# A change to a kernel

A Trainium2 kernel in raw Bass. Each change is traced through the code before it is run; then its result is given, and at the end why.

## The inputs

The reference program's inputs, by name, type and shape:

~~~text
x: float32 [8, 1024, 512]
ctx_1024: float32 [8, 1601, 512]
mask_SxS2_bk0: bool [1024, 1601]
g_xattn: float32 [1]
g_ffn: float32 [1]
L0_xattn_Wq: float32 [512, 512]
L0_xattn_bq: float32 [512]
L0_xattn_Wk: float32 [512, 512]
L0_xattn_bk: float32 [512]
L0_xattn_Wv: float32 [512, 512]
L0_xattn_bv: float32 [512]
L0_ffn_w_router: float32 [512]
L0_ffn_W1: float32 [512, 2048]
L0_ffn_b1: float32 [2048]
L0_ffn_W2: float32 [2048, 512]
L0_ffn_b2: float32 [512]
~~~

## The kernel

This version passes the check below. Parts that the changes do not touch are left out, as marked.

~~~python
from contextlib import ExitStack
import concourse.bass as bass
from concourse import mybir
F32 = mybir.dt.float32
F16 = mybir.dt.float16
U8 = mybir.dt.uint8
I32 = mybir.dt.int32
U32 = mybir.dt.uint32
ALU = mybir.AluOpType
ACT = mybir.ActivationFunctionType
AX = mybir.AxisListType
P = 128
BANK = 512
EPS = 1e-5
S_LN = 2.0 ** 2
S_A = 2.0 ** 4
S_W = 2.0 ** 8
S_Q = S_LN * S_A
S_CTX = 2.0 ** 4
S_P = 2.0 ** 12
S_OUT = 2.0 ** -2
S_G = 2.0 ** 6
# ... lines 23 to 32 left out
def share_banks(steps, banks, is_split):
    uses = {b: 0 for b in banks}
    splits = {b: 0 for b in banks}
    dealt = []
    for k, step in enumerate(steps):
        b = banks[k % len(banks)]
        uses[b] += 1
        splits[b] += is_split(step)
        dealt.append((step, b, uses[b], splits[b]))
    return {step: Bank(b, n, uses[b], m, splits[b]) for step, b, n, m in dealt}
def wait_apart(eng, sem, value, passed):
    eng.wait_ge(sem, value)
    eng.sem_inc(passed, 1)
def flamingo_gated_layer(nc, x, ctx_in, mask, g_xattn, g_ffn, Wq, bq, Wk, bk, Wv, bv, w_router, W1, b1, W2, b2, out):
    B, S, D = x.shape
    K = ctx_in.shape[1]
    F = W1.shape[1]
    TOP = S // 2
    DC = D // P
    QT = S // P
    HALF = S // 2
    KB = (K + P - 1) // P
    TAIL = KB - 1
# ... lines 56 to 63 left out
    K_EXP = 1.0 / (D ** 0.5) / (S_Q * S_CTX)
    h2_rows = nc.dram_tensor("h2_rows", [B * S, D], F32, kind="Internal").ap()
    slot_table = nc.dram_tensor("slot_table", [B * TOP, 2], F32, kind="Internal").ap()
    out_rows = out.rearrange("b s d -> (b s) d")
    with ExitStack() as whole:
# ... lines 69 to 84 left out
        tanh_f = keep("tanh_f", [P, 1], F32)
# ... lines 86 to 90 left out
        waits_passed = sem("waits_passed")
        with ExitStack() as part:
            def sb(name, shape, dt):
                return part.enter_context(nc.sbuf_tensor(name, shape, dt))
# ... lines 95 to 124 left out
            with nc.Block() as block:
# ... lines 126 to 142 left out
                def _(act):
                    with nc.allow_non_contiguous_dma(reason="a few hundred bias values, once"):
# ... lines 145 to 152 left out
                    nc.scalar.activation(tanh_f[:], gf_col[:], ACT.Tanh).then_inc(s_tanh, 1)
                    act.wait_ge(s_wv, 16)
                    nc.scalar.activation(wv_hi[:], wv_in[:], ACT.Copy, scale=S_W).then_inc(s_hi, 1)
                    for c in range(DC):
                        act.wait_ge(s_mm, c + 1)
                        nc.scalar.activation(a_hi[:, c, :], ps[c][:], ACT.Copy, scale=S_A).then_inc(s_hi, 1)
                    act.wait_ge(s_mm, DC + 2)
                    nc.scalar.activation(r_hi[:], ps[5][:, 0:DC], ACT.Copy, scale=S_W).then_inc(s_hi, 1)
                    act.wait_ge(s_mask, 16)
                    nc.scalar.activation(unseen[:], mask_in[:], ACT.Copy, scale=-1.0, bias=1.0).then_inc(s_hi, 1)
# ... lines 163 to 190 left out
                def _(dve):
# ... lines 192 to 200 left out
                    nc.vector.scalar_tensor_tensor(out=wv_lo[:], in0=wv_in[:], scalar=S_W, in1=wv_hi[:],
                                                   op0=ALU.mult, op1=ALU.subtract).then_inc(s_lo, 1)
                    for c in range(DC):
                        dve.wait_ge(s_hi, c + 2)
                        nc.vector.scalar_tensor_tensor(out=a_lo[:, c, :], in0=ps[c][:], scalar=S_A,
                                                       in1=a_hi[:, c, :], op0=ALU.mult,
                                                       op1=ALU.subtract).then_inc(s_lo, 1)
                    dve.wait_ge(s_mm, DC + 1)
                    nc.vector.tensor_scalar(q_bias[:], ps[4][:, 0:DC], S_Q, None, ALU.mult).then_inc(s_lo, 1)
                    dve.wait_ge(s_hi, DC + 2)
                    nc.vector.scalar_tensor_tensor(out=r_lo[:], in0=ps[5][:, 0:DC], scalar=S_W, in1=r_hi[:],
                                                   op0=ALU.mult, op1=ALU.subtract).then_inc(s_lo, 1)
                    dve.wait_ge(s_mm, DC + 3)
                    nc.vector.tensor_scalar(r_bias[:], ps[6][:, 0:1], S_Q * S_CTX, None,
                                            ALU.mult).then_inc(s_lo, 1)
                    dve.wait_ge(s_tanh, 2)
                    nc.vector.tensor_scalar(tanh_x[:], tanh_gx[:], 1.0 / (S_OUT * S_W), None,
                                            ALU.mult).then_inc(s_lo, 1)
                    nc.vector.tensor_scalar(bv_row[:], bv_in[:], tanh_gx[:], None, ALU.mult).then_inc(s_lo, 1)
# ... lines 220 to 223 left out
        with ExitStack() as part:
            def sb(name, shape, dt):
                return part.enter_context(nc.sbuf_tensor(name, shape, dt))
            def psem(name):
                return part.enter_context(nc.semaphore(name))
            x_in = [sb(f"x_in{s}", [P, D], F32) for s in range(2)]
            x_res = [sb(f"x_res{s}", [P, D], F32) for s in range(4)]
            h2 = [sb(f"h2_{s}", [P, D], F32) for s in range(2)]
            hT_hi = sb("hT_hi", [P, DC, S], F16)
            hT_lo = sb("hT_lo", [P, DC, S], F16)
            qT_hi = sb("qT_hi", [P, DC, S], F16)
            qT_lo = sb("qT_lo", [P, DC, S], F16)
            prob = [sb(f"prob{s}", [P, K], F32) for s in range(2)]
            pT_hi = sb("pT_hi", [P, KB, S], F16)
            pT_lo = sb("pT_lo", [P, KB, S], F16)
            c_in = [sb(f"c_in{s}", [P, D], F32) for s in range(4)]
            c_hi = sb("c_hi", [P, KB, D], F16)
            c_lo = sb("c_lo", [P, KB, D], F16)
            cT_hi = sb("cT_hi", [P, DC, K + 1], F16)
            cT_lo = sb("cT_lo", [P, DC, K + 1], F16)
            st1 = [sb(f"st1_{s}", [P, 6], F32) for s in range(2)]
            mv1 = [sb(f"mv1_{s}", [P, 2], F32) for s in range(2)]
            rs1 = [sb(f"rs1_{s}", [P, 1], F32) for s in range(2)]
# ... lines 247 to 252 stand in the diff
            rmax = [sb(f"rmax_{s}", [P, 1], F32) for s in range(2)]
            smax = [sb(f"smax_{s}", [P, 1], F32) for s in range(2)]
            shift = [sb(f"shift{s}", [P, 1], F32) for s in range(2)]
            rsum = [sb(f"rsum_{s}", [P, 1], F32) for s in range(2)]
            rinv = [sb(f"rinv_{s}", [P, 1], F32) for s in range(2)]
            o_scale = sb("o_scale", [P, QT], F32)
            junk = sb("junk", [P, D], F16)
            router8 = sb("router8", [P, QT], F32)
            full = [psem(f"bank_full{k}") for k in range(8)]
            hi_out = [psem(f"bank_hi_out{k}") for k in range(8)]
# ... lines 263 to 266 left out
            h2_stored = [psem(f"h2_stored{s}") for s in range(2)]
# ... lines 268 to 274 left out
            chunk_max = psem("chunk_max")
            row_max = psem("row_max")
            held_max = psem("held_max")
            shift_ready = psem("shift_ready")
            probs_ready = psem("probs_ready")
            row_sum = psem("row_sum")
            row_inv = psem("row_inv")
            scale_ready = psem("scale_ready")
            xbias_ready = psem("xbias_ready")
            ln2_stats = psem("ln2_stats")
# ... lines 285 to 290 stand in the diff
            r_kept = psem("router_kept")
            presets = psem("presets")
            def early_first():
                steps = [("stats", 0), ("stats", 1)]
                for t in range(QT):
# ... lines 296 to 302 stand in the diff
                    t = 4 * h
                    return ([("OT", h, 0)] + e * [("norm", t)] + [("OT", h, 1)]
# ... lines 305 to 311 stand in the diff
                        steps.append(("PT", t - 1))
                steps += e * [("stats", 0), ("stats", 1)]
                steps += contexts(0) + [("PT", QT - 1)] + e * [("norm", 3)] + [("O", 0)] + e * [("hT", 3)]
                for t in range(1, 4):
# ... lines 316 to 330 stand in the diff
                    if s[0] in ("S", "PT"):
                        out_ += [s + (c,) for c in range(NCH + 1)]
                    elif s[0] in ("Q", "R", "OT", "O"):
# ... lines 334 to 340 stand in the diff
                return b * QT + t + 1
            def is_drained(eng, step, b):
                g = at[step]
                eng.wait_ge(drained[g.index], g.use(b) + 1)
            def is_full(eng, step, b):
                g = at[step]
                eng.wait_ge(full[g.index], g.use(b))
            def is_free(eng, step, b):
                g = at[step]
                eng.wait_ge(drained[g.index], g.use(b))
# ... lines 351 to 369 left out
            def blocks_of(c):
                return range(c * CB, (c + 1) * CB) if c < NCH else range(TAIL, KB)
# ... lines 372 to 378 left out
            with nc.Block() as block:
                @block.sync
                def _(sp):
# ... lines 382 to 385 left out
                    def load_c(b, j, used):
                        rows = P if j < TAIL else TW
                        def slot_free():
                            if not isinstance(used, int) or used > 0:
                                sp.wait_ge(c_used[j % 4], used)
                        def load():
                            slot_free()
                            sp.dma_start(c_in[j % 4][0:rows, :], ctx_in[bass.ds(b, 1), j * P:j * P + rows, :]
                                         .rearrange("o p d -> p (o d)")).then_inc(c_loaded[j % 4], 16)
                        if j == TAIL:
                            load()
                        else:
                            with sp.If(seen[j // CB] > 0):
                                load()
                            with sp.Else():
                                slot_free()
                                sp.sem_inc(c_loaded[j % 4], 16)
                    def load_xres(b, t):
                        sp.wait_ge(y_stored[t % 4], 16 * (QT // 4 * b + t // 4 + 1))
                        sp.dma_start(x_res[t % 4][:], x[bass.ds(b, 1), t * P:(t + 1) * P, :]
                                     .rearrange("o p d -> p (o d)")).then_inc(xres_loaded[t % 4], 16)
                    def early_step(b, s):
# ... lines 408 to 416 stand in the diff
                        for j in range(4):
                            load_c(b, j, 0)
# ... lines 419 to 425 stand in the diff
                                load_x(b + 1, t)
                            for j in range(4):
                                load_c(b + 1, j, c_uses[j] * (b + 1))
# ... lines 429 to 435 stand in the diff
                                sp.wait_ge(h2_ready, turn(b, t))
                                sp.dma_start(h2_rows[bass.ds(b * S + t * P, P), :],
                                             h2[t % 2][:]).then_inc(h2_stored[t % 2], 16)
                                sp.wait_ge(y_ready, turn(b, t))
                                sp.dma_start(out_rows[bass.ds(b * S + t * P, P), :],
                                             x_res[t % 4][:]).then_inc(y_stored[t % 4], 16)
                                if t + 4 < QT:
                                    load_xres(b, t + 4)
                    over_batches(sp, early, main)
                    for s in range(4):
                        sp.wait_ge(y_stored[s], 16 * (QT // 4 * B + 1))
                    for s in range(2):
                        sp.wait_ge(h2_stored[s], 16 * (QT // 2 * B + 1))
                @block.gpsimd
                def _(pool):
# ... lines 451 to 453 left out
                    for s in range(4):
                        pool.sem_inc(y_stored[s], 16)
                    for s in range(2):
                        pool.sem_inc(h2_stored[s], 16)
                    def rstd(b, t, mv, rs, moments, eps_in, ready):
                        wait_apart(pool, moments, turn(b, t), waits_passed)
                        nc.gpsimd.tensor_scalar(rs[:], mv[:, 1:2], EPS, None, ALU.add).then_inc(eps_in, 1)
                        pool.wait_ge(eps_in, turn(b, t))
                        nc.gpsimd.tensor_tensor(rs[:], rs[:], minus_half[:], ALU.pow).then_inc(ready, 1)
                    def step(b, s):
                        if s[0] == "stats":
                            t = s[1]
                            rstd(b, t, mv1[t % 2], rs1[t % 2], ln1_moments, ln1_eps, ln1_rstd)
                    def early(b):
                        for s in early_first():
                            step(b, s)
                    def main(b, steps):
                        for s in steps:
                            if s[0] == "O":
                                t = s[1]
                                pool.wait_ge(xres_loaded[t % 4], 16 * (QT // 4 * b + t // 4 + 1))
# ... lines 475 to 480 stand in the diff
                @block.tensor
                def _(pe):
                    seen = [pe.value_load(seen_flags[0:1, c:c + 1], min_val=0, max_val=1) for c in range(NCH + 1)]
                    def products(dst, pairs, start=True, stop=True):
                        n = 3 * len(pairs)
                        k = 0
                        for sh, sl, mh, ml in pairs:
                            for st, mo in ((sh, mh), (sh, ml), (sl, mh)):
                                last = pe.matmul(dst, st, mo, start=start and k == 0,
# ... lines 490 to 492 left out
                    def Q(b, s):
                        _, h, c = s
                        g = at[s]
                        is_drained(pe, ("hT", 4 * h + 3), b)
# ... lines 497 to 501 left out
                    def R(b, s):
# ... lines 503 to 517 left out
                    def pass_on(b, s, c):
                        is_free(pe, s + (c,), b)
                        pe.sem_inc(full[at[s + (c,)].index], 1)
                    def S_(b, s):
                        t = s[1]
                        if t == 0:
                            pe.wait_ge(c_used[TAIL % 4], c_uses[TAIL % 4] * (b + 1))
                        if t % 4 == 0:
                            is_drained(pe, ("Q", t // 4, DC - 1), b)
# ... lines 527 to 541 left out
                    def PT(b, s):
                        pe.wait_ge(probs_ready, turn(b, s[1]))
# ... lines 544 to 550 left out
                    def OT(b, s):
                        _, h, c = s
                        g = at[s]
                        if c == 0:
                            is_drained(pe, ("PT", 4 * h + 3, NCH), b)
# ... lines 556 to 568 left out
                    def O(b, s):
                        t = s[1]
                        g = at[s]
                        if t % 4 == 0:
                            is_drained(pe, ("OT", t // 4, DC - 1), b)
# ... lines 574 to 577 left out
                    def hT(b, s):
                        t = s[1]
                        g = at[s]
                        pe.wait_ge(h_ready, turn(b, t))
# ... lines 582 to 593 left out
                        return last
                    def ctx(b, s):
                        j = s[1]
                        g = at[s]
                        pe.wait_ge(c_loaded[j % 4], 16 * (c_uses[j % 4] * b + j // 4 + 1))
                        is_free(pe, s, b)
                        if j == TAIL:
                            ctx_turned(s).then_inc(full[g.index], 1)
                        else:
                            with pe.If(seen[j // CB] > 0):
# ... lines 604 to 611 stand in the diff
                                does_early[s[0]](b, s)
                    def main(b, steps):
                        for s in steps:
                            if s[0] in does:
                                does[s[0]](b, s)
                            elif s[0] in does_early:
                                does_early[s[0]](b + 1, s)
                    over_batches(pe, early, main)
                @block.scalar
                def _(act):
                    seen = [act.value_load(seen_flags[0:1, c:c + 1], min_val=0, max_val=1) for c in range(NCH + 1)]
                    act.wait_ge(presets, 4)
                    def Q(b, s):
# ... lines 625 to 627 left out
                        nc.scalar.activation(qT_hi[:, c, h * HALF:(h + 1) * HALF], ps[g.index][:], ACT.Identity,
                                             bias=q_bias[:, c:c + 1]).then_inc(hi_out[g.index], 1)
                    def S_(b, s):
                        t = s[1]
                        def exp(c):
                            act.wait_ge(shift_ready, turn(b, t))
                            return nc.scalar.activation(prob[t % 2][:, cols(c)], prob[t % 2][:, cols(c)], ACT.Exp,
                                                        bias=shift[t % 2][:], scale=K_EXP,
# ... lines 636 to 638 left out
                    def PT(b, s):
                        t = s[1]
                        q = slice(t * P, (t + 1) * P)
                        def taken(c):
                            g = at[s + (c,)]
                            is_full(act, s + (c,), b)
                            nc.scalar.activation(pT_hi[:, c * CB:(c + 1) * CB, q],
                                                 ps[g.index][:, 0:CW].rearrange("p (j q) -> p j q", j=CB),
                                                 ACT.Copy, scale=S_P).then_inc(hi_out[g.index], 1)
                        def passed(c):
                            is_full(act, s + (c,), b)
                            act.sem_inc(hi_out[at[s + (c,)].index], 1)
                        over_chunks(act, seen, taken, passed)
                        g = at[s + (NCH,)]
                        is_full(act, s + (NCH,), b)
                        nc.scalar.activation(pT_hi[0:TW, TAIL, q], ps[g.index][0:TW, 0:P],
                                             ACT.Copy, scale=S_P).then_inc(hi_out[g.index], 1)
                    def OT(b, s):
                        _, h, c = s
                        g = at[s]
# ... lines 659 to 664 stand in the diff
                        is_full(act, s, b)
                        nc.scalar.activation(hT_hi[:, :, t * P:(t + 1) * P],
                                             ps[g.index][:].rearrange("p (c q) -> p c q", c=DC),
                                             ACT.Copy, scale=S_LN).then_inc(hi_out[g.index], 1)
                    def ctx(b, s):
                        j = s[1]
                        g = at[s]
                        w = P if j < TAIL else TW
                        def arrived():
                            act.wait_ge(c_loaded[j % 4], 16 * (c_uses[j % 4] * b + j // 4 + 1))
                            is_full(act, s, b)
                        def split():
                            arrived()
                            nc.scalar.activation(cT_hi[:, :, j * P:j * P + w],
                                                 ps[g.index][:].rearrange("p (c k) -> p c k", c=DC)[:, :, 0:w],
                                                 ACT.Copy, scale=S_CTX)
                            nc.scalar.activation(c_hi[0:w, j, :], c_in[j % 4][0:w, :], ACT.Copy,
                                                 scale=S_CTX).then_inc(hi_out[g.index], 1)
                        if j == TAIL:
                            split()
                        else:
                            with act.If(seen[j // CB] > 0):
                                split()
# ... lines 688 to 695 stand in the diff
                                does_early[s[0]](b, s)
                    def main(b, steps):
                        for k, s in enumerate(steps):
                            if s[0] == "S" and steps[k + 1][0] == "PT":
                                PT(b, steps[k + 1])
                                S_(b, s)
                            elif s[0] == "PT" and steps[k - 1][0] == "S":
                                continue
                            elif s[0] in does:
                                does[s[0]](b, s)
                            elif s[0] in does_early:
                                does_early[s[0]](b + 1, s)
                    over_batches(act, early, main)
                @block.vector
                def _(dve):
# ... lines 711 to 716 stand in the diff
                                                              op0=ALU.mult, op1=ALU.subtract)
                    def Q(b, s):
                        _, h, c = s
                        g = at[s]
                        q = slice(h * HALF, (h + 1) * HALF)
                        hi_is_out(dve, s, b)
                        nc.vector.scalar_tensor_tensor(out=qT_lo[:, c, q], in0=ps[g.index][:],
                                                       scalar=q_bias[:, c:c + 1], in1=qT_hi[:, c, q], op0=ALU.add,
                                                       op1=ALU.subtract).then_inc(drained[g.index], 1)
                    def R(b, s):
                        g = at[s]
                        is_full(dve, s, b)
                        nc.vector.tensor_scalar(r_all[:], ps[g.index][:, 0:QT], S_A * S_CTX / S_W, r_bias[:],
                                                ALU.mult, ALU.add).then_inc(drained[g.index], 1)
                    def S_(b, s):
                        t = s[1]
                        def masked(c, w):
                            g = at[s + (c,)]
                            return nc.vector.scalar_tensor_tensor(
                                out=prob[t % 2][:, cols(c)], in0=unseen[:, t, cols(c)], scalar=MASKED,
                                in1=ps[g.index][:, 0:w], op0=ALU.mult, op1=ALU.add)
# ... lines 738 to 745 left out
                        def passed(c):
                            is_full(dve, s + (c,), b)
                            dve.sem_inc(drained[at[s + (c,)].index], 1)
# ... lines 749 to 752 left out
                        dve.wait_ge(chunk_max, turn(b, t))
                        nc.vector.tensor_reduce(rmax[t % 2][:], cmax[t % 2][:], AX.X, ALU.max).then_inc(row_max, 1)
                        dve.wait_ge(row_max, turn(b, t))
                        if t == 0:
                            is_drained(dve, ("R",), b)
                        nc.vector.tensor_scalar(smax[t % 2][:], rmax[t % 2][:], FLOOR, r_all[:, t:t + 1], ALU.max,
                                                ALU.add).then_inc(held_max, 1)
                        dve.wait_ge(held_max, turn(b, t))
                        nc.vector.tensor_scalar(shift[t % 2][:], smax[t % 2][:], r_all[:, t:t + 1], -K_EXP, ALU.subtract,
                                                ALU.mult).then_inc(shift_ready, 1)
                    def PT(b, s):
# ... lines 764 to 771 left out
                        def passed(c):
                            hi_is_out(dve, s + (c,), b)
                            dve.sem_inc(drained[at[s + (c,)].index], 1)
# ... lines 775 to 779 left out
                        nc.vector.tensor_reduce(rsum[t % 2][:], csum[t % 2][:], AX.X, ALU.add).then_inc(row_sum, 1)
                        dve.wait_ge(row_sum, turn(b, t))
                        nc.vector.reciprocal(rinv[t % 2][:], rsum[t % 2][:]).then_inc(row_inv, 1)
                        dve.wait_ge(row_inv, turn(b, t))
                        nc.vector.tensor_scalar(o_scale[:, t:t + 1], rinv[t % 2][:], tanh_x[:], None,
                                                ALU.mult).then_inc(scale_ready, 1)
                    def OT(b, s):
# ... lines 787 to 790 left out
                        lo_half(qT_lo[:, c, q], ps[g.index][:], S_OUT / (S_P * S_CTX),
                                qT_hi[:, c, q]).then_inc(drained[g.index], 1)
                    def O(b, s):
                        t = s[1]
                        g = at[s]
                        xr = x_res[t % 4]
                        is_full(dve, s, b)
                        dve.wait_ge(xbias_ready, turn(b, t))
                        dve.wait_ge(scale_ready, turn(b, t))
                        nc.vector.scalar_tensor_tensor(out=xr[:], in0=ps[g.index][:], scalar=o_scale[:, t:t + 1],
                                                       in1=xr[:], op0=ALU.mult,
                                                       op1=ALU.add).then_inc(drained[g.index], 1)
                        is_drained(dve, s, b)
                        nc.vector.bn_stats(st2[t % 2][:], xr[:]).then_inc(ln2_stats, 1)
                        wait_apart(dve, ln2_stats, turn(b, t), waits_passed)
# ... lines 806 to 826 stand in the diff
                        dve.wait_ge(x_loaded[t % 2], 16 * (QT // 2 * b + t // 2 + 1))
                        nc.vector.bn_stats(st1[t % 2][:], x_in[t % 2][:]).then_inc(ln1_stats, 1)
                        wait_apart(dve, ln1_stats, turn(b, t), waits_passed)
                        nc.vector.bn_aggr(mv1[t % 2][:], st1[t % 2][:]).then_inc(ln1_moments, 1)
                    def norm(b, s):
                        t = s[1]
                        dve.wait_ge(ln1_rstd, turn(b, t))
                        nc.vector.tensor_scalar(x_in[t % 2][:], x_in[t % 2][:], mv1[t % 2][:, 0:1], rs1[t % 2][:],
                                                ALU.subtract, ALU.mult).then_inc(h_ready, 1)
                    def hT(b, s):
# ... lines 837 to 842 left out
                    def ctx(b, s):
# ... lines 844 to 846 left out
                        def arrived():
                            dve.wait_ge(c_loaded[j % 4], 16 * (c_uses[j % 4] * b + j // 4 + 1))
# ... lines 849 to 852 left out
                                    ps[g.index][:].rearrange("p (c k) -> p c k", c=DC)[:, :, 0:w], S_CTX,
                                    cT_hi[:, :, j * P:j * P + w]).then_inc(drained[g.index], 1)
                            lo_half(c_lo[0:w, j, :], c_in[j % 4][0:w, :], S_CTX,
                                    c_hi[0:w, j, :]).then_inc(c_used[j % 4], 1)
                        if j == TAIL:
                            split()
                        else:
                            with dve.If(seen[j // CB] > 0):
                                split()
                            with dve.Else():
# ... lines 863 to 870 stand in the diff
                    def main(b, steps):
                        for s in steps:
                            if s[0] in does:
                                does[s[0]](b, s)
                            else:
                                does_early[s[0]](b + 1, s)
                    over_batches(dve, early, main)
        with ExitStack() as part:
            def sb(name, shape, dt):
                return part.enter_context(nc.sbuf_tensor(name, shape, dt))
            def psem(name):
                return part.enter_context(nc.semaphore(name))
# ... lines 883 to 901 left out
            r_line = sb("r_line", [P, S], F32)
            cmp_junk = [sb(f"cmp_junk{s}", [P, S + P], F16) for s in range(2)]
# ... lines 904 to 948 left out
            def ffn_steps(prepare):
                steps = [("selT", s) for s in range(ST)]
                extra = {}
                if prepare:
                    extra = {1: [("line", 0), ("line", 1)], FT - 4: [("pick",)]}
                    for t in range(QT):
                        extra.setdefault(2 + t, []).append(("rank", t))
                    extra[1 + QT] = extra[1 + QT] + [("slots",)]
                for f in range(FT + 2):
                    if f < FT:
                        steps.append(("up", f))
                    if f == 0:
                        steps.append(("now",))
                    if f >= 2:
                        steps.append(("down", f - 2))
                    steps += extra.get(f, [])
                return steps + [("upd", s) for s in range(ST)]
            at = share_banks([s for s in ffn_steps(False) if s[0] in ("selT", "up")], [0, 1, 2],
                             lambda s: s[0] == "selT")
            at.update(share_banks([("line", 0), ("line", 1)], [7], lambda s: False))
            at.update({("upd", s): Bank(3 + s, 1, 1, 0, 0) for s in range(ST)})
# ... lines 970 to 985 left out
            with nc.Block() as block:
                @block.sync
                def _(sp):
                    sp.dma_start(b2_row[:], b2.partition_broadcast(P)).then_inc(small_loaded, 16)
                    with nc.allow_non_contiguous_dma(reason="two thousand bias values, once"):
# ... lines 991 to 1007 left out
                def _(pool):
# ... lines 1009 to 1017 left out
                    pool.sem_inc(adds_done, 1)
                    def fill_table(b):
                        wait_apart(pool, entry_ready, b + 1, waits_passed)
                        wait_apart(pool, slots_ready, b + 1, waits_passed)
# ... lines 1022 to 1025 left out
                    def gather(b):
                        wait_apart(pool, rows_ready, b + 1, waits_passed)
                        for s in range(ST):
                            pool.indirect_dma_start(sel[s][:], None, h2_rows,
                                                    bass.IndirectOffsetOnAxis(ap=row_next[:, s:s + 1], axis=0),
                                                    bounds_check=B * S - 1,
                                                    oob_is_err=True).then_inc(gathered, 16)
                    def main(b, steps):
                        for s in steps:
# ... lines 1035 to 1038 left out
                            if s[0] == "upd":
                                k = s[1]
                                wait_apart(pool, upd_ready, ST * b + k + 1, waits_passed)
                                pool.indirect_dma_start(out_rows,
                                                        bass.IndirectOffsetOnAxis(ap=row_now[:, k:k + 1], axis=0),
                                                        upd[k][:], None, bounds_check=B * S - 1, oob_is_err=True,
                                                        compute_op=ALU.add).then_inc(upd_added, 16)
                        pool.wait_ge(upd_added, 16 * ST * (b + 1))
                        pool.sem_inc(adds_done, 1)
# ... lines 1048 to 1110 left out
                def _(act):
                    nc.scalar.activation(e_neg[:], router[:], ACT.Exp, scale=-1.0).then_inc(sig_step, 1)
                    for n in range(NW):
                        act.wait_ge(w_loaded[n % NSLOT], 16 * (n // NSLOT + 1))
                        dst = w1_hi[:, n % DC, (n // DC) * D:(n // DC + 1) * D] if n < NW1 else w2_hi[:, n - NW1, :]
                        nc.scalar.activation(dst, w_in[n % NSLOT][:], ACT.Copy, scale=S_W).then_inc(w_hi_done, 1)
                    act.wait_ge(small_loaded, 32)
                    def main(b, steps):
                        for s in steps:
                            if s[0] == "selT":
                                g = at[s]
                                is_full(act, s, b)
                                nc.scalar.activation(selT_hi[:, :, s[1] * P:(s[1] + 1) * P],
                                                     ps[g.index][:].rearrange("p (c q) -> p c q", c=DC),
                                                     ACT.Copy, scale=S_LN).then_inc(hi_out[g.index], 1)
                            if s[0] == "up":
# ... lines 1127 to 1130 left out
                                nc.scalar.activation(act_f[f % 2][:], ps[g.index][:], ACT.Gelu_apprx_tanh,
                                                     bias=b1_col[:, f:f + 1],
                                                     scale=1.0 / (S_LN * S_W)).then_inc(drained[g.index], 1)
                                is_drained(act, s, b)
                                nc.scalar.activation(act_hi[f % 3][:], act_f[f % 2][:], ACT.Copy,
                                                     scale=S_G).then_inc(act_hi_done, 1)
                    over_batches(act, main)
                @block.vector
                def _(dve):
                    for k in range(8):
                        dve.sem_inc(drained[k], 1)
                    dve.sem_inc(act_ready, 2)
                    def take_scores(b):
# ... lines 1144 to 1146 left out
                        nc.vector.tensor_scalar(entry[:, :, 0], tok_iota[:], row_base[:], None,
                                                ALU.add)
                        nc.vector.tensor_copy(entry[:, :, 1], weight[:, bass.ds(b * QT, QT)]).then_inc(entry_ready, 1)
                        nc.vector.tensor_scalar(row_base[:], row_base[:], float(S), None, ALU.add).then_inc(bases, 1)
# ... lines 1151 to 1156 left out
                    def rank_tile(b, s):
# ... lines 1158 to 1162 left out
                        if t > 0:
                            nc.vector.tensor_scalar(junk[:, 0:t * P], r_line[:, 0:t * P], me, None, ALU.is_ge,
                                                    ALU.add, accum_out=counts[:, t, 0:1])
                        nc.vector.tensor_scalar(junk[:, t * P:S], r_line[:, t * P:S], me, None, ALU.is_gt,
                                                ALU.add, accum_out=counts[:, t, 1:2])
                        nc.vector.scalar_tensor_tensor(out=junk[:, S:S + P], in0=r_line[:, t * P:(t + 1) * P],
                                                       scalar=me, in1=below[:], op0=ALU.is_equal, op1=ALU.mult,
                                                       accum_out=counts[:, t, 2:3]).then_inc(counted, 1)
                    def slots(b):
                        dve.wait_ge(counted, QT * (b + 1))
                        nc.vector.tensor_reduce(rank[:], counts[:], AX.X, ALU.add).then_inc(ranked, 1)
                        dve.wait_ge(ranked, b + 1)
                        nc.vector.tensor_scalar(far[:], rank[:], float(TOP), FAR, ALU.is_ge,
                                                ALU.mult).then_inc(far_ready, 1)
                        dve.wait_ge(far_ready, b + 1)
                        nc.vector.scalar_tensor_tensor(out=slot_f[:], in0=rank[:], scalar=slot_base[:], in1=far[:],
                                                       op0=ALU.add, op1=ALU.add).then_inc(slotf_ready, 1)
                        dve.wait_ge(slotf_ready, b + 1)
                        nc.vector.tensor_copy(slot[:], slot_f[:]).then_inc(slots_ready, 1)
                        nc.vector.tensor_scalar(slot_base[:], slot_base[:], float(TOP), None,
                                                ALU.add).then_inc(bases, 1)
# ... lines 1184 to 1189 left out
                    nc.vector.tensor_scalar(e_one[:], e_neg[:], 1.0, None, ALU.add).then_inc(sig_step, 1)
# ... lines 1191 to 1193 left out
                    nc.vector.tensor_scalar(weight[:], sig[:], tanh_f[:], None, ALU.mult).then_inc(weight_ready, 1)
# ... lines 1195 to 1198 left out
                    for n in range(NW):
# ... lines 1200 to 1209 left out
                        nc.vector.scalar_tensor_tensor(out=lo, in0=w_in[n % NSLOT][:], scalar=S_W, in1=hi, op0=ALU.mult,
                                                       op1=ALU.subtract).then_inc(w_lo_done, 1)
                    pick(0)
                    dve.wait_ge(small_loaded, 32)
                    def main(b, steps):
                        for s in steps:
                            if s[0] == "selT":
# ... lines 1217 to 1219 left out
                                nc.vector.scalar_tensor_tensor(
                                    out=selT_lo[:, :, q], in0=ps[g.index][:].rearrange("p (c q) -> p c q", c=DC),
                                    scalar=S_LN, in1=selT_hi[:, :, q], op0=ALU.mult,
                                    op1=ALU.subtract).then_inc(drained[g.index], 1)
# ... lines 1224 to 1229 left out
                            elif s[0] == "up":
                                f = s[1]
                                dve.wait_ge(act_hi_done, FT * b + f + 1)
                                nc.vector.scalar_tensor_tensor(out=act_lo[f % 3][:], in0=act_f[f % 2][:], scalar=S_G,
                                                               in1=act_hi[f % 3][:], op0=ALU.mult,
                                                               op1=ALU.subtract).then_inc(act_ready, 1)
# ... lines 1236 to 1243 left out
                            elif s[0] == "upd":
# ... lines 1245 to 1247 left out
                                nc.vector.scalar_tensor_tensor(out=upd[k][:], in0=ps[g.index][:],
                                                               scalar=1.0 / (S_G * S_W), in1=b2_row[:], op0=ALU.mult,
                                                               op1=ALU.add).then_inc(drained[g.index], 1)
                                is_drained(dve, s, b)
                                nc.vector.tensor_scalar(upd[k][:], upd[k][:], weight_now[:, k:k + 1], None,
                                                        ALU.mult).then_inc(upd_ready, 1)
# ... lines 1254 to 1258 left out
def kernel(**inputs):
# ... lines 1260 to 1265 left out
    for name in _INS:
        a = _np.ascontiguousarray(inputs[name])
        arrays[f"in_{name}_dram"] = a
        args.append(nc.dram_tensor(f"in_{name}_dram", a.shape, _mybir.dt.from_np(a.dtype), kind="ExternalInput").ap())
    for i, (shape, dtype) in enumerate(_OUTS):
        dt = _mybir.dt.from_np(_np.dtype(dtype))
        args.append(nc.dram_tensor(f"out_{i}_dram", shape, dt, kind="ExternalOutput").ap())
# ... lines 1273 to 1275 left out
~~~

## The check

Each version is built for the chip and then run in the instruction-level simulator with its race detector on. The run must end, and the outputs must be finite and agree with the reference within bounds. A version can fail by a data race, a semaphore race, a deadlock, NaN or inf, wrong values, a read of memory that it has not written, or a refusal by the build. The simulator fills memory that was never written with NaN and refuses most reads of bytes that still belong to an earlier tile.

## Change 1, to the kernel above

~~~diff
--- before.py
+++ after.py
@@ -247,6 +247,9 @@
             st2 = [sb(f"st2_{s}", [P, 6], F32) for s in range(2)]
             mv2 = [sb(f"mv2_{s}", [P, 2], F32) for s in range(2)]
             rs2 = [sb(f"rs2_{s}", [P, 1], F32) for s in range(2)]
+            shift2 = [sb(f"shift2_{s}", [P, 1], F32) for s in range(2)]
+            y_mul = [sb(f"y_mul{s}", [P, 1], F32) for s in range(2)]
+            y_add = [sb(f"y_add{s}", [P, 1], F32) for s in range(2)]
             r_all = sb("r_all", [P, QT], F32)
             cmax = [sb(f"cmax{s}", [P, NCH + 1], F32) for s in range(2)]
             csum = [sb(f"csum{s}", [P, NCH + 1], F32) for s in range(2)]
@@ -285,6 +288,8 @@
             ln2_moments = psem("ln2_moments")
             ln2_eps = psem("ln2_eps")
             ln2_rstd = psem("ln2_rstd")
+            ln2_shift = psem("ln2_shift")
+            y_affine = psem("y_affine")
             h2_ready = psem("h2_ready")
             y_ready = psem("y_ready")
             r_done = psem("router_tile_done")
@@ -296,7 +301,7 @@
                     steps += [("norm", t), ("hT", t)]
                     if t + 2 < QT:
                         steps.append(("stats", t + 2))
-                return steps + [("ctx", j) for j in range(KB)]
+                return steps
             def main_steps(prepare):
                 e = prepare
                 def contexts(h):
@@ -305,7 +310,13 @@
                             + e * [("hT", t), ("norm", t + 1)] + [("OT", h, 2)]
                             + e * [("stats", t + 2), ("hT", t + 1)] + [("OT", h, 3)]
                             + e * [("norm", t + 2), ("stats", t + 3), ("hT", t + 2)])
-                steps = [("Q", h, c) for h in range(2) for c in range(DC)] + [("R",)]
+                steps, left = [], KB
+                for k in range(2 * DC):
+                    steps.append(("Q", k // DC, k % DC))
+                    n = -(-left // (2 * DC - k))
+                    steps += [("ctx", j) for j in range(KB - left, KB - left + n)]
+                    left -= n
+                steps.append(("R",))
                 for t in range(QT):
                     steps.append(("S", t))
                     if t > 0:
@@ -316,15 +327,11 @@
                     steps += [("O", t), ("Y", t - 1)] + e * (t > 1) * [("stats", t + 2)]
                 steps += contexts(1)
                 steps += e * [("norm", 7)] + [("Y", 3)] + e * [("hT", 7)]
-                blocks = list(range(KB)) if e else []
                 for t in range(4, QT):
-                    steps += [("ctx", j) for j in blocks[:3]]
-                    blocks = blocks[3:]
                     steps.append(("O", t))
                     if t > 4:
                         steps.append(("Y", t - 1))
-                steps += [("ctx", j) for j in blocks] + [("Y", QT - 1)]
-                return steps
+                return steps + [("Y", QT - 1)]
             def groups_main():
                 out_ = []
                 for s in main_steps(False):
@@ -334,7 +341,7 @@
                         out_.append(s)
                 return out_
             at = share_banks(groups_main(), [0, 1, 2, 3, 4, 5], lambda s: s[0] in ("Q", "PT", "OT"))
-            at.update(share_banks([s for s in early_first() if s[0] in ("hT", "ctx")], [6, 7],
+            at.update(share_banks([s for s in early_first() if s[0] == "hT"] + [("ctx", j) for j in range(KB)], [6, 7],
                                   lambda s: True))
             c_uses = [len(range(s, KB, 4)) for s in range(4)]
             def turn(b, t):
@@ -408,9 +415,6 @@
                         if s[0] == "hT" and s[1] + 2 < QT:
                             is_drained(sp, s, b)
                             load_x(b, s[1] + 2)
-                        if s[0] == "ctx" and s[1] + 4 < KB:
-                            j = s[1]
-                            load_c(b, j + 4, c_uses[j % 4] * b + j // 4 + 1)
                     def early(b):
                         for t in range(2):
                             load_x(b, t)
@@ -419,7 +423,9 @@
                         for s in early_first():
                             early_step(b, s)
                     def main(b, steps):
-                        prepare = ("ctx", 0) in steps
+                        prepare = ("hT", 0) in steps
+                        for j in range(4, KB):
+                            load_c(b, j, c_uses[j % 4] * b + j // 4)
                         if prepare:
                             is_full(sp, ("Q", 0, 0), b)
                             for t in range(2):
@@ -429,7 +435,7 @@
                         for t in range(4):
                             load_xres(b, t)
                         for s in steps:
-                            if s[0] in ("hT", "ctx"):
+                            if s[0] == "hT":
                                 early_step(b + 1, s)
                             if s[0] == "Y":
                                 t = s[1]
@@ -475,6 +481,14 @@
                                 nc.gpsimd.tensor_tensor(x_res[t % 4][:], x_res[t % 4][:], bv_row[:],
                                                         ALU.add).then_inc(xbias_ready, 1)
                                 rstd(b, t, mv2[t % 2], rs2[t % 2], ln2_moments, ln2_eps, ln2_rstd)
+                                wait_apart(pool, ln2_rstd, turn(b, t), waits_passed)
+                                nc.gpsimd.tensor_scalar(shift2[t % 2][:], mv2[t % 2][:, 0:1], rs2[t % 2][:], -1.0,
+                                                        ALU.mult, ALU.mult).then_inc(ln2_shift, 1)
+                                nc.gpsimd.tensor_scalar(y_mul[t % 2][:], rs2[t % 2][:], tanh_f[:], 1.0, ALU.mult,
+                                                        ALU.add)
+                                wait_apart(pool, ln2_shift, turn(b, t), waits_passed)
+                                nc.gpsimd.tensor_scalar(y_add[t % 2][:], shift2[t % 2][:], tanh_f[:], None,
+                                                        ALU.mult).then_inc(y_affine, 1)
                             else:
                                 step(b + 1, s)
                     over_batches(pool, early, main)
@@ -604,8 +618,8 @@
                                 ctx_turned(s).then_inc(full[g.index], 1)
                             with pe.Else():
                                 pe.sem_inc(full[g.index], 1)
-                    does = {"Q": Q, "R": R, "S": S_, "PT": PT, "OT": OT, "O": O}
-                    does_early = {"hT": hT, "ctx": ctx}
+                    does = {"Q": Q, "R": R, "S": S_, "PT": PT, "OT": OT, "O": O, "ctx": ctx}
+                    does_early = {"hT": hT}
                     def early(b):
                         for s in early_first():
                             if s[0] in does_early:
@@ -659,6 +673,17 @@
                         is_full(act, s, b)
                         nc.scalar.activation(qT_hi[:, c, h * HALF:(h + 1) * HALF], ps[g.index][:], ACT.Copy,
                                              scale=S_OUT / (S_P * S_CTX)).then_inc(hi_out[g.index], 1)
+                    def Y(b, s):
+                        t = s[1]
+                        xr = x_res[t % 4]
+                        act.wait_ge(y_affine, turn(b, t))
+                        act.wait_ge(h2_stored[t % 2], 16 * (QT // 2 * b + t // 2 + 1))
+                        act.wait_ge(r_done, turn(b, t))
+                        nc.scalar.activation(h2[t % 2][:], xr[:], ACT.Identity, bias=shift2[t % 2][:],
+                                             scale=rs2[t % 2][:]).then_inc(h2_ready, 1)
+                        act.wait_ge(h2_ready, turn(b, t))
+                        nc.scalar.activation(xr[:], xr[:], ACT.Identity, bias=y_add[t % 2][:],
+                                             scale=y_mul[t % 2][:]).then_inc(y_ready, 1)
                     def hT(b, s):
                         t = s[1]
                         g = at[s]
@@ -688,8 +713,8 @@
                             with act.Else():
                                 arrived()
                                 act.sem_inc(hi_out[g.index], 1)
-                    does = {"Q": Q, "S": S_, "PT": PT, "OT": OT}
-                    does_early = {"hT": hT, "ctx": ctx}
+                    does = {"Q": Q, "S": S_, "PT": PT, "OT": OT, "Y": Y, "ctx": ctx}
+                    does_early = {"hT": hT}
                     def early(b):
                         for s in early_first():
                             if s[0] in does_early:
@@ -711,6 +736,7 @@
                     seen = [dve.value_load(seen_flags[0:1, c:c + 1], min_val=0, max_val=1) for c in range(NCH + 1)]
                     for k in range(8):
                         dve.sem_inc(drained[k], 1)
+                    dve.sem_inc(r_done, 2)
                     dve.wait_ge(presets, 4)
                     def lo_half(dst, src, scale, hi):
                         return nc.vector.scalar_tensor_tensor(out=dst, in0=src, scalar=scale, in1=hi,
@@ -806,21 +832,14 @@
                         nc.vector.bn_aggr(mv2[t % 2][:], st2[t % 2][:]).then_inc(ln2_moments, 1)
                     def Y(b, s):
                         t = s[1]
-                        xr = x_res[t % 4]
-                        dve.wait_ge(ln2_rstd, turn(b, t))
-                        dve.wait_ge(h2_stored[t % 2], 16 * (QT // 2 * b + t // 2 + 1))
-                        nc.vector.tensor_scalar(h2[t % 2][:], xr[:], mv2[t % 2][:, 0:1], rs2[t % 2][:],
-                                                ALU.subtract, ALU.mult).then_inc(h2_ready, 1)
                         dve.wait_ge(h2_ready, turn(b, t))
-                        nc.vector.scalar_tensor_tensor(out=xr[:], in0=h2[t % 2][:], scalar=tanh_f[:], in1=xr[:],
-                                                       op0=ALU.mult, op1=ALU.add).then_inc(y_ready, 1)
                         if t > 0:
-                            dve.wait_ge(r_done, turn(b, t - 1))
+                            dve.wait_ge(r_done, turn(b, t - 1) + 2)
                         nc.vector.scalar_tensor_tensor(out=junk[:], in0=h2[t % 2][:], scalar=1.0, in1=router_row[:],
                                                        op0=ALU.mult, op1=ALU.mult,
                                                        accum_out=router8[:, t:t + 1]).then_inc(r_done, 1)
                         if t == QT - 1:
-                            dve.wait_ge(r_done, turn(b, t))
+                            dve.wait_ge(r_done, turn(b, t) + 2)
                             nc.vector.tensor_copy(router[:, bass.ds(b * QT, QT)], router8[:]).then_inc(r_kept, 1)
                     def stats(b, s):
                         t = s[1]
@@ -863,8 +882,8 @@
                                 arrived()
                                 dve.sem_inc(drained[g.index], 1)
                                 dve.sem_inc(c_used[j % 4], 1)
-                    does = {"Q": Q, "R": R, "S": S_, "PT": PT, "OT": OT, "O": O, "Y": Y}
-                    does_early = {"stats": stats, "norm": norm, "hT": hT, "ctx": ctx}
+                    does = {"Q": Q, "R": R, "S": S_, "PT": PT, "OT": OT, "O": O, "Y": Y, "ctx": ctx}
+                    does_early = {"stats": stats, "norm": norm, "hT": hT}
                     def early(b):
                         for s in early_first():
                             does_early[s[0]](b, s)
~~~

### Trace

1. Hunks in order.
- 247: adds shift2, y_mul, y_add, each two slots of [P,1] fp32.
- 285: adds semaphores ln2_shift, y_affine.
- 296, 305, 316: "ctx" leaves early_first and the tail of main_steps. It is now dealt among the eight Q steps at the head of main.
- 334: banks 6 and 7 are still dealt hT first, then ctx 0..KB-1.
- 408, 419, 429: SP loads c_in blocks 4..KB-1 at the head of main(b). prepare is tested by ("hT", 0).
- 475: Pool, after rstd, computes shift2, y_mul, y_add and raises y_affine.
- 604, 688, 863: ctx moves from does_early to does, so it runs with b instead of b+1.
- 659: ACT gains Y, which writes h2, then x_res.
- 711: DVE pre-raises r_done by 2.
- 806: DVE's Y keeps only the router dot product and the final copy, with r_done waits raised by 2.

2. Do banks 6 and 7 still count correctly? The deal is hT 0..7, then ctx 0..KB-1. Execution is hT(0) in early, ctx(0) at the head of main(0), hT(1) later in main(0), ctx(1) at the head of main(1). Per batch that is hT then ctx, the dealt order, on PE, ACT and DVE alike. The counts agree.

3. Can the new ctx place overwrite cT_hi or c_hi while PE still reads batch b-1? ACT's split waits `is_full(act, s, b)`, raised by PE's ctx, which PE issues after its S and OT of b-1. The Trainium skill's TensorE page says matmuls start and complete in program order, so the old reads are over. DVE's halves follow ACT through hi_out. Before S, `pe.wait_ge(c_used[TAIL % 4], c_uses[TAIL % 4] * (b + 1))` stands at t = 0, after all ctx steps of the same batch. That holds.

4. Are the c_in loads numbered right? The old call for j+4 passed c_uses*b + j//4 + 1. The new one for j passes c_uses*b + j//4. For j = 4, b = 0 both give 1, for j = 8 both give 2. Blocks 0..3 of b+1 wait c_uses[j]*(b+1), the whole of batch b.

5. Can SP hang at the head of main? load_c(b, 4) needs ctx 0 done by DVE, which needs Q(0,0) and block 0. Blocks 0..3 come from early, or from main(b-1). Q needs hT of b, whose x loads SP issued earlier. Nothing ahead of the last ctx needs the x or x_res loads that SP issues afterwards. No cycle there.

6. Y's round trip: ACT Y(t) needs y_affine t (Pool, after DVE O(t)), h2_stored, and r_done turn(b,t). With 2 preset, r_done >= 8b+t+1 means 8b+t-1 dot products, that is up to t-2, the last reader of h2[t%2]. At t = 0 and 1 of b = 0 the preset alone meets values 1 and 2. At b = 1, t = 0 it needs 9, so 7 dots, up to t = 6 of batch 0: correct. DVE's own turn(b, t-1) + 2 counts dot t-1. DVE Y(t) waits h2_ready from ACT, and ACT never waits for a later DVE step. No hang, and the semaphore's increments all come from DVE in order.

7. Values: h2 = rs*x - mean*rs is the normalisation. y = x*(rs*tanh_f + 1) - mean*rs*tanh_f equals x + tanh_f*h2. The formulas match the old code.

8. Operand legality: ACTIVATE takes scale and bias as [128,1] pointers, as the ScalarE page says. Pool's operands are all SBUF, fp32. tanh_f is written in part one and kept. Every new [P,1] buffer is written by Pool before ACT's first read through y_affine. y_mul carries no increment, but y_add follows it on the same Pool queue. The GPSIMD cores are each strict FIFO and work on the same partitions in both, so y_affine covers it.

9. On ACT itself, `act.wait_ge(h2_ready, turn(b, t))` separates the read of xr by the first activation from its overwrite by the second. xr was written by DVE O(t), which precedes ln2_moments, Pool and y_affine. Closed by that chain.

10. Now reuse of the two-slot scalars: what stops Pool at O(t) from overwriting the slot that ACT's Y(t-2) reads? Take t = 2, slot 0, b = 0. Pool at O(2) waits xres_loaded[2] >= 16, raised by a load issued before the steps loop; then `wait_apart(pool, moments, turn(b, t), waits_passed)` for ln2_moments >= 3, then only its own ln2_eps, ln2_rstd, ln2_shift.

11. ln2_moments 3 comes from DVE's O(2). DVE order here is O1, Y0, O2, since main_steps writes `steps += [("O", t), ("Y", t - 1)]`. DVE's Y(0) waits `dve.wait_ge(h2_ready, turn(b, t))`, value 1. That increment belongs to ACT's first activation, which reads shift2[0] and rs2[0]. So the overwrites of rs2[0] and shift2[0] are ordered.

12. ACT's second activation reads `bias=y_add[t % 2][:]` and `scale=y_mul[t % 2][:]` and raises y_ready. Who waits on y_ready? In the printed lines only SP, before storing x_res. Does SP's store reach Pool by t = 2? The store raises y_stored[0], which gates load_xres(b, 4), which gates Pool at O(4), not at O(2).

13. Other paths from ACT's second activation of Y(0) to Pool at O(2): DVE's O(2) also waits full of its bank (PE), xbias_ready (Pool), scale_ready (DVE) and its own drained. PE's O(2) has the OT wait only at t % 4 == 0, and its bank was last used six dealt groups earlier, ahead of Y(0). Between Y0 and O2 the step list holds no ACT step at all, hT(3) having come before O1. So no path exists: `tensor_scalar(y_mul[t % 2][:], ...)` for t = 2, and y_add after it, can overwrite slot 0 while ACT still reads it.

14. The same at other trips. t = 3 against Y(1): likewise open. t = 4 against Y(2): ACT's OT(1,·) follows Y(2) and O(4) needs OT drained, so it is ordered. t = 6 against Y(4): xres_loaded for 6 covers only Y(2)'s store, so it is open; t = 7 against Y(5) too. The old code had all of Y's moment reads on DVE ahead of O(t), so ln2_moments ordered them; the second ACT read has lost that protection.

15. Would it also damage values? On typical timing ACT's second activation starts right after the first, while DVE still has the dot product, the O combine, bn_stats and bn_aggr to do, and Pool several instructions more. Wrong numbers are unlikely in the run; the accesses are nonetheless unordered.

16. Weighing: bank counts, loads, r_done offsets and algebra hold. The one fault found is the write-after-read on y_mul and y_add between Pool's O(t) and ACT's second activation of Y(t-2), first at t = 2. It is unordered on every schedule, so the race detector is expected to report it first. The forecast is a data race.

Verdict before the run: it fails with a data race (chance of passing: 10 in 100).

### Result

The version failed with a data race.

~~~text
RaceCondition: Single-core race (core 0)
WRITE(y_mul0) without proper synchronization with prior op READ(y_mul0) which is Activation instruction #81, but this WRITE is only synchronized with Activation instructions through #80.
Prior Instruction I-7512 : ACT Activation wait:S[h2_ready]>=R[Activation_tmp_6671] out=[dt.float32@x_res0_set:[[512, 128], [1, 512]]] in=[dt.float32@x_res0_set:[[512, 128], [1, 512]], dt.float32@y_add0_set:[[1, 128], [1, 1]], dt.float32@y_mul0_set:[[1, 128], [1, 1]], 0] func=ActivationFunctionType.Identity  update:S[y_ready]++1
Current Instruction I-1068 :  PL TensorScalarPtr out=[dt.float32@y_mul0_set:[[1, 128], [1, 1]]] in=[dt.float32@rs2_0_set:[[1, 128], [1, 1]], dt.float32@tanh_f_set:[[1, 128], [1, 1]], 1] op0=AluOpType.mult reverse0=False op1=AluOpType.add reverse1=False apply_transpose=False is_tensor_scalar_addr=False is_scalar_tensor_tensor=False is_tensor_tensor_scan=False negate_second_output=False 
~~~

## Trying a fix

Step 13 found it. The WRITE of `y_mul0` is Pool's at O(2); READ #81 is ACT's second activation of Y(0), which raises `y_ready`, while synchronization reaches only #80. Pool must wait for that count from t = 2, which also covers `y_add` and t = 5 without preparation.

~~~diff
--- before.py
+++ after.py
@@ -485,4 +485,6 @@
                                 nc.gpsimd.tensor_scalar(shift2[t % 2][:], mv2[t % 2][:, 0:1], rs2[t % 2][:], -1.0,
                                                         ALU.mult, ALU.mult).then_inc(ln2_shift, 1)
+                                if t > 1:
+                                    pool.wait_ge(y_ready, turn(b, t - 2))
                                 nc.gpsimd.tensor_scalar(y_mul[t % 2][:], rs2[t % 2][:], tanh_f[:], 1.0, ALU.mult,
                                                         ALU.add)
~~~

`y_ready` at `turn(b, t - 2)` orders both scalar overwrites after ACT's Y(t-2), and later increments follow on ACT. Trips 0 and 1 are ordered by the OT steps between batches. Y(t-2) always stands before O(t) in the list, so no cycle is seen. The first run stopped early, so a later fault in the moved ctx steps or left-out lines remains the main risk. Chance of passing: 81 in 100.

The patched version passed the check.

The pass confirms that this wait ends the reported race. The patched version was not run on a chip. It cures the fault: both overwrites follow the second activation of Y(t-2). At t = 4, and at t = 5 with preparation, the order already existed through OT or hT. Pool gives up writing these scalars ahead of that activation; the change stays whole. That the message's pair is Y(0) and O(2) is inferred: `x_res0` with `y_mul0` also fits Y(4) and O(6).

## Why change 1 failed

A semaphore orders only what precedes the increment that a wait counts. DVE's `dve.wait_ge(h2_ready, turn(b, t))` covers ACT's first activation in Y, not the one after it.

Before the change Y read `mv2` and `rs2` on DVE ahead of O(t+2), so `ln2_moments` protected `rs2` from Pool's overwrite, and `y_mul` did not exist.

A chip has the same hazard: the Trainium skill's architecture page calls unsynchronised concurrent access real. Neither version was run on a chip, so whether values are corrupted there is not shown.

The trace in hindsight. The forecast was right, by the real cause. Steps 10 to 13 decided it: step 11 closed `rs2` and `shift2`, step 12 followed `y_ready` to O(4) instead of O(2), and step 13 left `y_mul` and `y_add` open. Step 14's list of open trips leaves out t = 5 against Y(3), which is open in a batch without preparation: `contexts(1)` then comes before Y(3) and no ACT step follows it before O(5).

Recounts agree: `ln2_moments` is 3 at O(2); r_done 9 means 7 dot products; loads 4 and 8 wait for 1 and 2.

Step 13's search of other paths rests partly on left-out lines of PE's O. Step 15's claim that damaged values are unlikely is a guess, not run. The patched version's pass bears out the closures in steps 2 to 9 for the simulator only.

To carry over. When a per-tile step moves to another engine and splits into two instructions, check for each operand of the second one that the slot's next writer waits, directly or through a chain of waits, on that instruction's own increment, or on that of a compute instruction or drain that follows it on its engine, not on the first one's.
